# A change to a kernel

A Trainium2 kernel in Tile for eight cores. Each change is traced through the code before it is run; then its result is given, and at the end why.

## The inputs

From the reference program:

~~~python
kernel_name = 'mk_decoder_preln_d1_seqx_r2_2489bd'
~~~

The reference program's inputs, by name, type and shape, before any split over the cores:

~~~text
x: bfloat16 [8, 100, 512]
ctx_1024: bfloat16 [8, 722, 512]
L0_attn_Wi: bfloat16 [512, 512]
L0_attn_bi: bfloat16 [512]
L0_attn_Wg: bfloat16 [512, 512]
L0_attn_bg: bfloat16 [512]
L0_attn_Wo: bfloat16 [512, 512]
L0_attn_bo: bfloat16 [512]
L0_xattn_gamma_media: bfloat16 [512]
L0_xattn_beta_media: bfloat16 [512]
L0_xattn_gamma_lat: bfloat16 [512]
L0_xattn_beta_lat: bfloat16 [512]
L0_xattn_Wq: bfloat16 [512, 1024]
L0_xattn_bq: bfloat16 [1024]
L0_xattn_Wkv: bfloat16 [512, 2048]
L0_xattn_bkv: bfloat16 [2048]
L0_xattn_Wo: bfloat16 [1024, 512]
L0_xattn_bo: bfloat16 [512]
L0_ffn_Wr: bfloat16 [512, 8]
L0_ffn_br: bfloat16 [8]
L0_ffn_W1: bfloat16 [8, 512, 2048]
L0_ffn_W2: bfloat16 [8, 2048, 512]
~~~

## The kernel

This version passes the check below. Parts that the changes do not touch are left out, as marked.

~~~python
import numpy as np
import concourse.bass as bass
import concourse.tile as tile
from concourse.libnrt import PhysicalAddress, get_dma_mask_from_physical
from concourse.replica_groups import logical_to_physical_core_id
from concourse import mybir
BF = mybir.dt.bfloat16
F32 = mybir.dt.float32
U32 = mybir.dt.uint32
A = mybir.AluOpType
AF = mybir.ActivationFunctionType
X = mybir.AxisListType.X
ALL = ("core_a", "core_b", "hbm")
EPS = 1e-5
T, D, M, H, DH, FF, E = 100, 512, 722, 8, 128, 2048, 8
CAP = 128
def input_shard_spec():
    return {
        "x": (ALL, None, None),
        "ctx_1024": (ALL, None, None),
        "L0_ffn_W1": (("core_b", "hbm"), None, None),
        "L0_ffn_W2": (("core_b", "hbm"), None, None),
    }
def kernel(tc, ins, outs):
# ... lines 25 to 50 left out
    ):
        cnt = [0]
        def big(tag):
            cnt[0] += 1
            return psb.tile([128, 512], F32, name=f"{tag}{cnt[0]}", tag=tag)
        def mm():
            cnt[0] += 1
            return psm.tile([128, 512], F32, name=f"mm{cnt[0]}", tag="mm")
        def mmb():
            cnt[0] += 1
            return psm.tile([128, 1024], BF, name=f"mb{cnt[0]}", tag="mm")
        def W(shape, name, dt=BF):
            return wp.tile(shape, dt, name=name)
        def S(shape, name, dt=F32):
            return sp.tile(shape, dt, name=name)
        early_cm = tc.sbuf_pool(name="early", bufs=1)
        ep = early_cm.__enter__()
        def EW(shape, name, dt=BF):
            return ep.tile(shape, dt, name=name)
        man_cm = tc.manual_schedule(engines={mybir.EngineType.PE, mybir.EngineType.DVE, mybir.EngineType.Activation, mybir.EngineType.SP, mybir.EngineType.Pool})
        man_cm.__enter__()
        def load(dst, src):
            nc.sync.dma_start(out=dst, in_=src)
        def row(n):
            return ins[n][:].unsqueeze(0)
        def cols(n, d0, sz):
            return ins[n][d0:d0 + sz * 128].rearrange("(c p) -> c p", p=128)
# ... lines 78 to 102 left out
        def small(dst, src):
            nc.gpsimd.dma_start(out=dst, in_=src)
# ... lines 105 to 130 left out
        idb = cbt[:, 0:128]
        tri = cbt[:, 128:256]
        iota1 = cbt[:, 256:512]
        idf = cft[:, 0:128]
        iota8 = cft[:, 128:136]
        colid = cft[:, 136:152]
        def more_small():
            small(rows[0:1, 1024:1536], row("L0_attn_bo"))
            small(prow_b[0:4, :], cols("L0_xattn_gamma_lat", 0, 4))
            small(prow_b[4:8, :], cols("L0_xattn_beta_lat", 0, 4))
            small(prow_b[8:16, :], cols("L0_xattn_bq", 0, 8))
            small(prow_b[16:24, :], cols("L0_xattn_bkv", 1024, 8))
            small(rows[0:1, 1536:2048], row("L0_xattn_bo"))
# ... lines 144 to 149 left out
        V = W([128, 7, H, 129], "V")
        onesd = W([128, 128], "onesd", F32)
        sende = S([T, 16], "sende", U32)
        def memsets():
            nc.gpsimd.memset(cT[:, :, M:768], 0.0)
            nc.gpsimd.memset(lnT[:, :, T:128], 0.0)
            nc.gpsimd.memset(V[:, :, :, 128:129], 1.0)
            nc.gpsimd.memset(onesd[:], -1.0 / D)
        nc.scalar.preload_act_table(AF.Exp)
        def warm(n):
            pw = mm()
            for _ in range(n):
                nc.tensor.matmul(pw[:], lhsT=ones[:], rhs=wz[:], start=True, stop=True)
        def ln_stats(src, name, k1=1.0, k2=EPS):
            st = S([T, 6], name + "_st")
            mv = S([T, 2], name + "_mv")
            r = S([T, 1], name + "_r")
            nc.vector.bn_stats(st[:], src)
            nc.vector.bn_aggr(mv[:], st[:])
            ve = S([T, 1], name + "_ve")
            nc.vector.tensor_scalar(ve[:], mv[:, 1:2], k1, k2, A.mult, A.add)
            nc.gpsimd.tensor_tensor(r[:], ve[:], nhalf[:T, 0:1], A.pow)
            return mv, r
        def normalize(dst, src, mv, r):
            nc.vector.tensor_scalar(dst, src, mv[:, 0:1], r[:], A.subtract, A.mult)
# ... lines 175 to 179 left out
        def media_bn(j):
            nc.vector.bn_stats(cst[:nrow[j], j, :], ctx_sb[:nrow[j], j, :])
        def media_aggr(j):
            nc.vector.bn_aggr(cmv[:nrow[j], j, :], cst[:nrow[j], j, :])
        def media_rstd(j0, j1):
            nc.vector.tensor_scalar(cve[:, j0:j1].unsqueeze(2), cmv[:, j0:j1, 1:2], EPS, None, A.add)
            nc.gpsimd.tensor_tensor(cr[:, j0:j1], cve[:, j0:j1], nhalf[:, j0:j1], A.pow)
        def media_norm(j0, j1):
            for j in range(j0, j1):
                rr = nrow[j]
                nc.vector.tensor_scalar(cn[:rr, j, :], ctx_sb[:rr, j, :], cmv[:rr, j, 0:1], cr[:rr, j:j + 1], A.subtract, A.mult)
        def media_T(j0, j1):
# ... lines 192 to 194 left out
            pts = [psb.tile([128, 1024], BF, name=f"mt{cnt[0]}{t}", tag=t) for t in ("sa", "sb")]
# ... lines 196 to 200 left out
            def evac():
                for c in range(4):
                    v = pts[c // 2][:, c % 2 * w:c % 2 * w + c1 - c0]
                    if c < 2:
                        nc.vector.tensor_scalar(cT[:, c, c0:c1], v, gm[:, c:c + 1], bm[:, c:c + 1], A.mult, A.add)
                    else:
                        nc.scalar.activation(cT[:, c, c0:c1], v, AF.Identity, bias=bm[:, c:c + 1], scale=gm[:, c:c + 1])
            return evac
        def transpose_act(src):
            pt = mmb()
            for c in range(4):
                nc.tensor.transpose(pt[:, c * T:(c + 1) * T], src[:, c * 128:(c + 1) * 128], idb[:T, :T])
            return pt
        def vblock(j, n):
            rr = nrow[j]
            p = mm()
            for dc in range(4):
                lh = cT[:, dc, j * 128:j * 128 + rr] if j < 6 else lnT[:, dc, 0:T]
                nc.tensor.matmul(p[:rr, :], lhsT=lh, rhs=wv[:, dc, n * 512:(n + 1) * 512], start=(dc == 0), stop=(dc == 3))
            nc.scalar.copy(V[:rr, j, n * 4:n * 4 + 4, 0:128], p[:rr, :].rearrange("p (h d) -> p h d", h=4))
        xnT = S([128, 4, T], "xnT", BF)
        def proj(wt, bias_off):
            p = mm()
            for c in range(4):
                for dc in range(4):
                    nc.tensor.matmul(p[:, c * T:(c + 1) * T], lhsT=wt[:, dc, c * 128:(c + 1) * 128], rhs=xnT[:, dc, :], start=(dc == 0), stop=False)
                nc.tensor.matmul(p[:, c * T:(c + 1) * T], lhsT=rows[:, bias_off + c * 128:bias_off + (c + 1) * 128], rhs=ones[:, 0:T], start=False, stop=True)
            return p
# ... lines 229 to 285 left out
        for c in range(4):
            nc.tensor.matmul(po1[:T, :], lhsT=hT[:, c, :], rhs=woT[:, c, :], start=(c == 0), stop=False)
        nc.tensor.matmul(po1[:T, :], lhsT=ones[:, 0:T], rhs=bo2, start=False, stop=True)
        x1 = S([T, D], "x1")
        nc.vector.scalar_tensor_tensor(x1[:], po1[:T, :], -0.5, x_sb[:], A.mult, A.add)
# ... lines 291 to 293 left out
        pb_ = mmb()
        nc.tensor.transpose(pb_[:, 0:24], prow_b[:], idb[:24, :24])
        vblock(5, 0)
        pcol_b = W([128, 24], "pcol_b", F32)
# ... lines 298 to 305 left out
        for c in range(4):
            nc.tensor.transpose(ptl[c // 2][:, c % 2 * T:(c % 2 + 1) * T], ln[:, c * 128:(c + 1) * 128], idb[:T, :T])
        for c in range(4):
            src = ptl[c // 2][:, c % 2 * T:(c % 2 + 1) * T]
            if c < 2:
                nc.vector.tensor_scalar(lnT[:, c, 0:T], src, gl[:, c:c + 1], bl[:, c:c + 1], A.mult, A.add)
            else:
                nc.scalar.activation(lnT[:, c, 0:T], src, AF.Identity, bias=bl[:, c:c + 1], scale=gl[:, c:c + 1])
        vblock(4, 1)
        qT = S([128, H, T], "qT", BF)
        def qhalf(hh):
            p = mm()
            for k in range(4):
                h = hh * 4 + k
                for dc in range(4):
                    nc.tensor.matmul(p[:, k * T:(k + 1) * T], lhsT=wq[:, dc, h * 128:(h + 1) * 128], rhs=lnT[:, dc, 0:T], start=(dc == 0), stop=(dc == 3))
            nc.vector.scalar_tensor_tensor(qT[:, hh * 4:hh * 4 + 4, :], p[:, 0:400].rearrange("p (k t) -> p k t", k=4), DH ** -0.5, bqs[:, hh * 4:hh * 4 + 4].unsqueeze(2).to_broadcast([128, 4, T]), A.mult, A.add)
        us = {}
        def u_head(h):
            p = mm()
            for dc in range(4):
                nc.tensor.matmul(p[:, dc * T:(dc + 1) * T], lhsT=wkT[:, h, dc * 128:(dc + 1) * 128], rhs=qT[:, h, :], start=True, stop=True)
            u = rp.tile([128, 4, T], BF, name=f"u{h}", tag="u", bufs=3)
            nc.vector.tensor_copy(u[:], p[:, 0:400].rearrange("p (c t) -> p c t", c=4))
            us[h] = u
        Ps = {}
        def sim_head(h):
            ps = [big("sa"), big("sb")]
            P = rp.tile([128, 7, T], BF, name=f"P{h}", tag="P", bufs=3)
            for g, (c0, c1) in enumerate(((0, 4), (4, 7))):
                for c in range(c0, c1):
                    for dc in range(4):
                        lh = cT[:, dc, c * 128:(c + 1) * 128] if c < 6 else lnT[:, dc, :]
                        nc.tensor.matmul(ps[g][:, (c - c0) * T:(c - c0 + 1) * T], lhsT=lh, rhs=us[h][:, dc, :], start=(dc == 0), stop=(dc == 3))
                v = ps[g][:, 0:(c1 - c0) * T]
                nc.vector.tensor_scalar(v, v, 60.0, -60.0, A.min, A.max)
                nc.scalar.activation(P[:, c0:c1, :].rearrange("p c t -> p (c t)"), v, AF.Exp)
            Ps[h] = P
# ... lines 344 to 347 left out
        def av_head(h):
# ... lines 349 to 355 left out
            if k == 1:
# ... lines 357 to 360 left out
                ob = rp.tile([T, 2, 128], BF, name=f"ob{hp}", tag="ob", bufs=2)
                nc.vector.tensor_tensor(ob[:], pvv[:, :, 0:128], rz.to_broadcast([T, 2, 128]), A.mult)
                obs[hp] = ob
        def attention_flag():
            okz = S([T, H], "okz")
            nc.gpsimd.tensor_scalar(okz[:], rzt[:], 1e-26, None, A.is_ge)
            okw = S([T, H], "okw")
            nc.gpsimd.tensor_scalar(okw[:], rzt[:], 1e16, None, A.is_le)
            nc.gpsimd.tensor_tensor(okz[:], okz[:], okw[:], A.mult)
            nc.gpsimd.tensor_scalar(sende[:, 8:16], okz[:], -1.0, 1.0, A.mult, A.add)
        def ot_pair(hp):
            pt = mmb()
            for k in range(2):
                nc.tensor.transpose(pt[:, k * T:(k + 1) * T], obs[hp][:, k, :], idb[:T, :T])
            nc.vector.tensor_tensor(oT[:, hp * 2:hp * 2 + 2, :], pt[:, 0:200].rearrange("p (k t) -> p k t", k=2), bv[:, hp * 2:hp * 2 + 2].unsqueeze(2).to_broadcast([128, 2, T]), A.add)
        qhalf(0)
        vblock(5, 1)
# ... lines 378 to 383 left out
        x1p = [S([T, D], "x1hi", BF), S([T, D], "x1lo", BF)]
        nc.gpsimd.tensor_copy(x1p[0][:], x1[:])
        nc.gpsimd.tensor_tensor(x1p[1][:], x1[:], x1p[0][:], A.subtract)
        wrf = W([128, 4, E], "wrf", F32)
        nc.gpsimd.tensor_copy(wrf[:], wr_b[:])
        brf = W([128, E], "brf", F32)
        nc.gpsimd.tensor_copy(brf[:], br_b[:])
        wrc = W([128, 4, E], "wrc", F32)
        XS = [slice(0, 128), slice(128, 256), slice(256, 512)]
        allx = [W([T, 8, XS[n].stop - XS[n].start], f"allx{n}") for n in range(3)]
        def allx_chunk(c, b):
            n, o = min(c, 2), (128 if c == 3 else 0)
            return allx[n][:, bass.ds(half * 4 + b, 1), o:o + 128].rearrange("p o d -> p (o d)")
        alle = W([T, 8, 16], "alle", U32)
        cc_cm = tc.collective(replica_groups=[list(range(8))], shared_outs=[a[:] for a in allx] + [alle[:]], sems=4)
        cc = cc_cm.__enter__()
        for h in range(1, 8):
            if h + 1 < 8:
                u_head(h + 1)
            sim_head(h)
            av_head(h - 1)
            if h >= 4 and h % 2 == 0:
                ot_pair(h // 2 - 2)
            if h == 3:
                pidv = nc.vector.partition_id()
            if h == 5:
                pm_ = mm()
                for c in range(4):
                    nc.tensor.matmul(pm_[:, 0:E], lhsT=onesd[:], rhs=wrf[:, c, :], start=(c == 0), stop=(c == 3))
                nc.vector.tensor_tensor(wrc[:], wrf[:], pm_[:, 0:E].unsqueeze(1).to_broadcast([128, 4, E]), A.add)
        px2 = [mm(), mm()]
        C2 = [slice(0, 256), slice(256, 512)]
        def out_proj(n, hs, last=False):
            for h in hs:
                nc.tensor.matmul(px2[n][:T, 0:256], lhsT=oT[:, h, :], rhs=wxo[:, h, C2[n]], start=False, stop=last and h == H - 1)
        for n in range(2):
            nc.tensor.matmul(px2[n][:T, 0:256], lhsT=ones[:, 0:T], rhs=rows[:, 1536 + n * 256:1792 + n * 256], start=True, stop=False)
        for n in range(2):
            for part in x1p:
                nc.tensor.matmul(px2[n][:T, 0:256], lhsT=idb[:T, :T], rhs=part[:, C2[n]], start=False, stop=False)
        ot_pair(2)
        av_head(7)
# ... lines 426 to 429 left out
        for n in range(2):
            out_proj(n, range(6, 8), True)
        x2 = S([T, D], "x2")
        st2 = S([T, 2, 6], "st2")
        nc.scalar.copy(x2[:, C2[0]], px2[0][:T, 0:256])
        nc.vector.tensor_copy(x2[:, C2[1]], px2[1][:T, 0:256])
        for n in range(2):
# ... lines 437 to 441 left out
        r = S([T, 1], "ln2_r")
        nc.gpsimd.tensor_tensor(r[:], ve[:], nhalf[:T, 0:1], A.pow)
        warm(1)
        ptf = [mm(), mm()]
        for c in range(4):
            nc.tensor.transpose(ptf[c // 2][:, c % 2 * T:(c % 2 + 1) * T], x2[:, c * 128:(c + 1) * 128], idf[:T, :T])
        x3T = S([128, 4, T], "x3T")
        for n in range(2):
            nc.scalar.copy(x3T[:, n * 2:n * 2 + 2, :], ptf[n][:, 0:2 * T].rearrange("p (c t) -> p c t", c=2))
        send = [S([T, XS[n].stop - XS[n].start], f"send{n}", BF) for n in range(3)]
        nmr = S([T, 1], "nmr")
        nc.gpsimd.tensor_scalar(nmr[:], mv[:, 0:1], r[:], -1.0, A.mult, A.mult)
        for n in range(3):
            nc.scalar.activation(send[n][:], x2[:, XS[n]], AF.Identity, bias=nmr[:], scale=r[:])
        inc = [None] * 4
        pr = mm()
        for c in range(4):
            nc.tensor.matmul(pr[:T, 0:E], lhsT=x3T[:, c, :], rhs=wrc[:, c, :], start=(c == 0), stop=(c == 3))
        zc = S([T, E], "zc")
        nc.vector.scalar_tensor_tensor(zc[:], pr[:T, 0:E], r[:], brf[:T], A.mult, A.add)
        nc.vector.tensor_scalar(zc[:], zc[:], 16.6355, None, A.min)
        mx = S([T, 8], "mx")
        nc.vector.max(mx[:], zc[:])
        nc.vector.max_index(sende[:, 0:8], mx[:], zc[:])
        inc[3] = cc.remote_dma_broadcast_einops(alle[:], sende[:], remote_sem=cc.sems[3], repeat="R p f -> S p R f")
        for n in range(3):
            inc[n] = cc.remote_dma_broadcast_einops(allx[n][:], send[n][:], remote_sem=cc.sems[n], repeat="R p f -> S p R f")
        prob = S([T, 1], "prob")
        nc.scalar.activation(prob[:], mx[:, 0:1], AF.Tanh, scale=0.5)
        nc.scalar.preload_act_table(AF.Gelu)
        warm(8)
        cc.wait_inc(cc.sems[3], inc[3], acquire=[alle[:]])
        for n in range(3):
            cc.wait_inc(cc.sems[n], inc[n], acquire=[allx[n][:]])
        cc_cm.__exit__(None, None, None)
        early_cm.__exit__(None, None, None)
        late_cm = tc.sbuf_pool(name="late", bufs=1, reuse_waits="tile")
        lp = late_cm.__enter__()
        def L(shape, name, dt=F32):
            return lp.tile(shape, dt, name=name)
        mo = S([T, 2, 4], "mo", BF)
        al4 = alle[:, bass.ds(pidv // 4 * 4, 4), 0:1].rearrange("p b o -> p o b")
        nc.vector.tensor_tensor(mo[:], al4.to_broadcast([T, 2, 4]), owt[:T, 0:2].unsqueeze(2).to_broadcast([T, 2, 4]), A.is_equal)
        pn = mm()
        for b in range(4):
            nc.tensor.matmul(pn[:, 0:2], lhsT=ones[:T, :], rhs=mo[:, :, b], start=(b == 0), stop=(b == 3))
        pc = mm()
        pcv = pc[:T, 0:8].rearrange("p (k b) -> p k b", k=2)
        nc.tensor.matmul(pcv, lhsT=tri[:T, :T], rhs=mo[:], start=True, stop=False, skip_group_check=True)
        for b in range(3):
            nc.tensor.matmul(pcv[:, :, b + 1:4], lhsT=ones[:T, 0:T], rhs=mo[:, :, b:b + 1].to_broadcast([T, 2, 3 - b]), start=False, stop=(b == 2), skip_group_check=True)
        nk = S([128, 2], "nk", mybir.dt.int32)
        nc.vector.tensor_scalar(nk[:], pn[:, 0:2], 1.0, float(CAP), A.max, A.min)
        key = S([T, 2, 4], "key")
        nc.vector.scalar_tensor_tensor(key[:], pcv, 1.0, mo[:], A.add, A.mult)
        hh_ = L([128, 2, 16, CAP], "hh", BF)
        yT = L([128, 8, CAP], "yT", BF)
        nc.gpsimd.memset(yT[:], 0.0)
        here = L([32, 2], "here", BF)
        nc.gpsimd.memset(here[:], 0.0)
        here_all = L([32, 8, 2], "here_all", BF)
        fall0 = L([T, 8, 256], "fall0", BF)
        fall1 = L([T, 8, 256], "fall1", BF)
        nc.gpsimd.memset(fall0[:], 0.0)
        nc.gpsimd.memset(fall1[:], 0.0)
        Pm = L([T, 4, 2, CAP], "Pm", BF)
        for b in range(4):
            for k in range(2):
                nc.vector.tensor_scalar(Pm[:, b, k, :], iota1[:T, 0:CAP], key[:, k, b:b + 1], None, A.is_equal)
        eid = S([T, 1], "eid")
        nc.vector.tensor_copy(eid[:], sende[:, 0:1])
        nc.vector.tensor_scalar(prob[:], prob[:], 0.5, 0.5, A.mult, A.add)
        me = S([T, E], "me", BF)
        nc.vector.tensor_scalar(me[:], iota8[:T], eid[:], None, A.is_equal)
        pwl = mm()
        for _ in range(3):
            nc.tensor.matmul(pwl[:, 0:512], lhsT=ones[:], rhs=w1[:, 0, 0, 0:512], start=True, stop=True)
        pe_n = [nc.tensor.shape_register(k) for k in range(2)]
        act_n = [nc.scalar.shape_register(k) for k in range(2)]
        act_y = [nc.scalar.shape_register(2 + k) for k in range(2)]
        for k in range(2):
            n_act = nc.values_load(nk[0:1, k:k + 1], engines=[mybir.EngineType.Activation], min_val=1, max_val=CAP, skip_runtime_bounds_check_because="the vector engine clamps the count")
            nc.scalar.move_shape([act_n[k]], [[(1, n_act), (CAP, 4)]])
            nc.scalar.move_shape([act_y[k]], [[(1, n_act)]])
        xg = L([128, 4, 2 * CAP], "xg", BF)
        def pe_count(k):
            n_pe = nc.values_load(nk[0:1, k:k + 1], engines=[mybir.EngineType.PE], min_val=1, max_val=CAP, skip_runtime_bounds_check_because="the vector engine clamps the count")
            nc.tensor.move_shape([pe_n[k]], [[(1, n_pe)]])
        pe_count(0)
        pxg = [[mm()], [mm()], [mm()], [big("sa"), big("sb")]]
        for c, b in [(c, b) for b in range(4) for c in (0, 1)] + [(c, b) for c in (2, 3) for b in range(4)]:
            for k, p in enumerate(pxg[c]):
                kv = slice(0, 2) if len(pxg[c]) == 1 else slice(k, k + 1)
                nc.tensor.matmul(p[:, 0:256 // len(pxg[c])], lhsT=allx_chunk(c, b), rhs=Pm[:, b, kv, :], start=(b == 0), stop=(b == 3))
        nc.vector.tensor_copy(xg[:, 0, :], pxg[0][0][:, 0:256])
        nc.scalar.copy(xg[:, 1, :], pxg[1][0][:, 0:256])
        nc.vector.tensor_copy(xg[:, 2, :], pxg[2][0][:, 0:256])
        nc.scalar.copy(xg[:, 3, 0:CAP], pxg[3][0][:, 0:CAP])
        nc.vector.tensor_copy(xg[:, 3, CAP:], pxg[3][1][:, 0:CAP])
        rt = S([T, 8], "rt")
        nc.vector.tensor_copy(rt[:], alle[:, :, 0:1].rearrange("p b o -> p (b o)"))
        bad = S([T, 8, 8], "bad", BF)
        nc.vector.tensor_copy(bad[:], alle[:, :, 8:16])
        mall = S([T, E, 8], "mall", BF)
        nc.vector.tensor_tensor(mall[:], rt[:].unsqueeze(1).to_broadcast([T, E, 8]), iota8[:T].unsqueeze(2).to_broadcast([T, E, 8]), A.is_equal)
        msel = S([T, E, 8], "msel")
        nc.vector.tensor_tensor(msel[:], mall[:], owt[:T, 10:18].unsqueeze(1).to_broadcast([T, E, 8]), A.mult)
        mred = S([T, E], "mred")
        nc.vector.tensor_reduce(mred[:], msel[:], X, A.add)
        mredb = S([T, E], "mredb", BF)
        nc.vector.tensor_copy(mredb[:], mred[:])
        def ffn1(k, whole):
            for f4 in range(4):
                p = mm()
                for i, dc in [(i, dc) for dc in range(4) for i in range(4)] if k == f4 == 0 else [(i, dc) for i in range(4) for dc in range(4)]:
                    f = f4 * 4 + i
                    o = p[:, i * CAP:(i + 1) * CAP]
                    v = xg[:, dc, k * CAP:(k + 1) * CAP]
                    if not whole:
                        o, v = o.shape_from_register(pe_n[k]), v.shape_from_register(pe_n[k])
                    nc.tensor.matmul(o, lhsT=w1[:, k, dc, f * 128:(f + 1) * 128], rhs=v, start=(dc == 0 and (i == 0 or not k == f4 == 0)), stop=(dc == 3), skip_group_check=(k == f4 == 0))
                o = hh_[:, k, f4 * 4:f4 * 4 + 4, :]
                v = p[:].rearrange("p (k s) -> p k s", k=4)
                if not whole:
                    o, v = o.shape_from_register(act_n[k]), v.shape_from_register(act_n[k])
                nc.scalar.activation(o, v, AF.Gelu)
        ffn1(0, False)
        pe_count(1)
        pf = big("sa")
        nc.tensor.matmul(pf[:, 0:64], lhsT=ones[:T, :], rhs=mall[:].rearrange("p e b -> p (e b)"), start=True, stop=True)
        nc.tensor.matmul(pf[:, 64:128], lhsT=ones[:T, :], rhs=bad[:], start=True, stop=True)
        nload = S([128, 16], "nload")
        nc.vector.tensor_reduce(nload[:], pf[:, 0:64].rearrange("p (g b) -> p g b", b=4), X, A.add)
        nmax = S([128, 2], "nmax")
        nc.vector.tensor_reduce(nmax[:, 0:1], nload[:], X, A.max)
        nc.vector.tensor_reduce(nmax[:, 1:2], pf[:, 64:128], X, A.max)
        nc.vector.tensor_scalar(nmax[:, 0:1], nmax[:, 0:1], CAP + 0.5, None, A.is_gt)
        flagi = S([128, 1], "flagi", mybir.dt.int32)
        nc.vector.tensor_scalar(flagi[:], nmax[:, 1:2], 0.5, nmax[:, 0:1], A.is_gt, A.max)
        pa = big("sb")
        nc.tensor.matmul(pa[:T, 0:E], lhsT=tri[:T, :T], rhs=me[:], start=True, stop=False)
        nc.tensor.matmul(pa[:T, 0:E], lhsT=ones[:T, 0:T], rhs=mredb[:], start=False, stop=True)
        mslot = S([T, E], "mslot")
        nc.vector.tensor_tensor(mslot[:], pa[:T, 0:E], me[:], A.mult)
        slot = S([T, 1], "slot")
        nc.vector.tensor_reduce(slot[:], mslot[:], X, A.add)
        kk = S([T, 1], "kk")
        ok = S([T, 1], "ok")
        nc.vector.tensor_scalar(ok[:], slot[:], float(CAP), None, A.is_lt)
        nc.vector.scalar_tensor_tensor(kk[:], eid[:], float(CAP), slot[:], A.mult, A.add)
        nc.vector.scalar_tensor_tensor(kk[:], kk[:], 1.0, ok[:], A.add, A.mult)
        nc.vector.tensor_scalar(kk[:], kk[:], 1.0, None, A.subtract)
        ffn1(1, False)
        ALLR = [list(range(8))]
        UNITS = [(c, k) for c in range(4) for k in range(2)]
        C4 = [slice(c * 128, (c + 1) * 128) for c in range(4)]
        y_sb = {u: L([128, 128], f"y{u[0]}{u[1]}", BF) for u in UNITS}
        ally = {u: L([128, 4, 128], f"ally{u[0]}{u[1]}", BF) for u in UNITS}
        FC = [slice(0, 256), slice(256, 384), slice(384, 512)]
        fin = [L([T, FC[n].stop - FC[n].start], f"fin{n}", BF) for n in range(3)]
        fall = [fall0[:], fall1[:, :, 0:128], fall1[:, :, 128:256]]
        def phys(arm, rank):
            return logical_to_physical_core_id(arm.logical - arm.logical % 8 + rank, arm.node_id_4)
        def address(arm, rank):
            return PhysicalAddress.from_phys(phys(arm, rank), node_id=arm.node_id_4)
        def engines(arm, rank):
            mask = get_dma_mask_from_physical(int(arm) % 128, phys(arm, rank))
            return [e for e in range(16) if mask >> e & 1]
        with tc.collective(replica_groups=ALLR, shared_outs=[ally[u][:] for u in UNITS] + [fall0[:], fall1[:], here_all[:]], sems=9) as cc:
            told = cc.remote_dma_broadcast_einops(here_all[:], here[:], remote_sem=cc.sems[8], repeat="R p f -> S p R f")
            cc.wait_inc(cc.sems[8], told, acquire=[here_all[:]])
            def sem_of(u):
                return cc.sems[u[0] + u[1] if u[0] == 3 else u[0]]
            def second(u):
                c, k = u
                i = UNITS.index(u)
                p = mm()
                o = p[:, 0:CAP].shape_from_register(pe_n[k])
                for f in range(16):
                    nc.tensor.matmul(o, lhsT=w2[:, k, f, C4[c]], rhs=hh_[:, k, f, :].shape_from_register(pe_n[k]), start=(f == 0), stop=(f == 15))
                nc.scalar.activation(yT[:, i, :].shape_from_register(act_y[k]), p[:, 0:CAP].shape_from_register(act_y[k]), AF.Copy)
            def send_back(u):
                i = UNITS.index(u)
                cnt[0] += 1
                pt = psb.tile([128, 1024], BF, name=f"yt{cnt[0]}", tag=("sa", "sb")[i % 2])
                nc.tensor.transpose(pt[:, 0:128], yT[:, i, :], idb)
                nc.vector.tensor_copy(y_sb[u][:], pt[:, 0:128])
            def send_all():
                for arm in tc.SwitchCoreId([mybir.EngineType.Pool]):
                    me_ = arm.logical % 8
                    ranks = range(me_ // 4 * 4, me_ // 4 * 4 + 4)
                    free = set(range(16))
                    masks = []
                    for r_ in ranks:
                        mine = [e for e in engines(arm, r_) if e in free][:4]
                        assert len(mine) == 4
                        free -= set(mine)
                        masks.append(sum(1 << e for e in mine))
                    for u in UNITS:
                        moves = []
                        for r_, mask in zip(ranks, masks):
                            pa_ = address(arm, r_)
                            moves.append(bass.RemoteDMATransfer(dma_engine_mask=mask, src=bass.Src(y_sb[u][:]), dst=bass.Dst(ally[u][:, me_ % 4, :], rid=pa_.rid, pnc=pa_.pnc, write_sem=sem_of(u).sem)))
                        cc.remote_dma_fused(moves)
                    pa_ = address(arm, 0)
                    for n in range(3):
                        cc.remote_dma(fall[n][:, arm.logical % 8, :], fin[n][:], remote_sem=cc.sems[5 + n], pid=pa_.pnc, routing_id=pa_.rid, dma_engine_mask=sum(1 << e for e in engines(arm, 0)))
                    if arm.logical % 8 == 0:
                        at = {phys(arm, r_): r_ for r_ in range(8)}
                        total = sum(get_dma_mask_from_physical(p_, int(arm) % 128).bit_count() for p_ in at)
                        for n in range(3):
                            cc.wait_inc(cc.sems[5 + n], total, acquire=[fall[n]])
            pz = [None] * 3
            def combine(c):
                n, o = max(0, c - 1), (128 if c == 1 else 0)
                if o == 0:
                    pz[n] = mm()
                if c < 3:
                    cc.wait_inc(cc.sems[c], 32, acquire=[ally[c, 0][:], ally[c, 1][:]])
                for k in range(2):
                    if c == 3:
                        cc.wait_inc(cc.sems[3 + k], 16, acquire=[ally[c, k][:]])
                    for e2 in range(4):
                        nc.tensor.matmul(pz[n][:T, o:o + 128], lhsT=U[:, e2 * 2 + k, :], rhs=ally[c, k][:, e2, :], start=(k == 0 and e2 == 0), stop=(k == 1 and e2 == 3))
            def finish(n):
                w = FC[n].stop - FC[n].start
                nc.vector.scalar_tensor_tensor(fin[n][:], pz[n][:T, 0:w], prob[:], x2[:, FC[n]], A.mult, A.add)
            def store(n):
                if n == 0:
                    nc.sync.dma_start(out=outs[0][:, :, 0:256].rearrange("r p f -> p r f"), in_=fall0[:])
                else:
                    nc.sync.dma_start(out=outs[0][:, :, 256:512].rearrange("r p f -> p r f"), in_=fall1[:])
            for ui, u in enumerate(UNITS):
                second(u)
                if ui == 1:
                    pk = big("sb")
                    nc.tensor.matmul(pk[:, 0:T], lhsT=kk[:].to_broadcast([T, 128]), rhs=idf[:T, :T], start=True, stop=True)
                    kr = S([128, T], "kr")
                    nc.vector.tensor_copy(kr[:], pk[:, 0:T])
                    U = L([128, E, T], "U", BF)
                if ui >= 1:
                    send_back(UNITS[ui - 1])
                    if ui < 5:
                        for i in range(2 * ui - 2, 2 * ui):
                            nc.vector.tensor_scalar(U[:, i, :], kr[:], colid[:, i:i + 1], None, A.is_equal)
            combine(0)
            send_back(UNITS[7])
# ... lines 689 to 693 left out
            store(1)
        flag = nc.values_load(flagi[0:1, 0:1], min_val=0, max_val=1)
        with tc.If(flag > 0), tc.sbuf_pool(name="gen", bufs=1) as gp:
            def G(shape, name, dt=F32):
                return gp.tile(shape, dt, name=name)
            ghere = G([32, 8, 2], "ghere", BF)
            nc.gpsimd.tensor_copy(ghere[:], here_all[:])
            gmx = G([T, 3], "gmx")
            gmn = G([T, 1], "gmn")
            gP = G([T, 896], "gP", BF)
            for h in range(H):
# ... lines 705 to 707 left out
                for g, src, s0, s1, p0, b0 in pieces:
                    for dc in range(4):
                        nc.tensor.matmul(ps[g][:T, b0:b0 + s1 - s0], lhsT=us[h][:, dc, :], rhs=src[:, dc, s0:s1], start=(dc == 0), stop=(dc == 3))
                for i, (g, src, s0, s1, p0, b0) in enumerate(pieces):
                    nc.vector.tensor_reduce(gmx[:, i:i + 1], ps[g][:T, b0:b0 + s1 - s0], X, A.max)
                nc.vector.tensor_reduce(gmn[:], gmx[:], X, A.max)
# ... lines 714 to 717 left out
                for c in range(7):
                    nc.tensor.transpose(pt[:nrow[c], c * T:(c + 1) * T], gP[:, c * 128:c * 128 + nrow[c]], idb[:T, :T])
                P = rp.tile([128, 7, T], BF, name=f"gP{h}", tag="P", bufs=3)
                for c in range(7):
# ... lines 722 to 726 left out
            px = mm()
            nc.tensor.matmul(px[:T, :], lhsT=ones[:, 0:T], rhs=rows[:, 1536:2048], start=True, stop=False)
            nc.tensor.matmul(px[:T, :], lhsT=idf[:T, :T], rhs=x1[:], start=False, stop=False)
            for h in range(H):
                nc.tensor.matmul(px[:T, :], lhsT=oT[:, h, :], rhs=wxo[:, h, :], start=False, stop=(h == H - 1))
            nc.scalar.copy(x2[:], px[:T, :])
            gmv, gr = ln_stats(x2[:], "gln")
            gsend = G([T, D], "gsend", BF)
            normalize(gsend[:], x2[:], gmv, gr)
            ptf = mm()
            for c in range(4):
                nc.tensor.transpose(ptf[:, c * T:(c + 1) * T], x2[:, c * 128:(c + 1) * 128], idf[:T, :T])
            nc.scalar.copy(x3T[:], ptf[:, 0:400].rearrange("p (c t) -> p c t", c=4))
            pr = mm()
            for c in range(4):
                nc.tensor.matmul(pr[:T, 0:E], lhsT=x3T[:, c, :], rhs=wrc[:, c, :], start=(c == 0), stop=(c == 3))
            nc.vector.scalar_tensor_tensor(zc[:], pr[:T, 0:E], gr[:], brf[:T], A.mult, A.add)
            nc.vector.tensor_scalar(zc[:], zc[:], 16.6355, None, A.min)
            nc.vector.max(mx[:], zc[:])
            nc.vector.max_index(sende[:, 0:8], mx[:], zc[:])
            nc.vector.tensor_copy(eid[:], sende[:, 0:1])
            nc.scalar.activation(prob[:], mx[:, 0:1], AF.Tanh, scale=0.5)
            nc.vector.tensor_scalar(prob[:], prob[:], 0.5, 0.5, A.mult, A.add)
            nc.vector.tensor_scalar(me[:], iota8[:T], eid[:], None, A.is_equal)
            with tc.collective(replica_groups=ALLR, shared_outs=[a[:] for a in allx] + [alle[:]], sems=1) as cg:
                n_in = 0
                for n in range(3):
                    n_in += cg.remote_dma_broadcast_einops(allx[n][:], gsend[:, XS[n]], remote_sem=cg.sems[0], repeat="R p f -> S p R f")
                n_in += cg.remote_dma_broadcast_einops(alle[:], sende[:], remote_sem=cg.sems[0], repeat="R p f -> S p R f")
                cg.wait_inc(cg.sems[0], n_in, acquire=[a[:] for a in allx] + [alle[:]])
            al4 = alle[:, bass.ds(pidv // 4 * 4, 4), 0:1].rearrange("p b o -> p o b")
            nc.vector.tensor_tensor(mo[:], al4.to_broadcast([T, 2, 4]), owt[:T, 0:2].unsqueeze(2).to_broadcast([T, 2, 4]), A.is_equal)
            pc = mm()
            pcv = pc[:T, 0:8].rearrange("p (k b) -> p k b", k=2)
            nc.tensor.matmul(pcv, lhsT=tri[:T, :T], rhs=mo[:], start=True, stop=False, skip_group_check=True)
            for b in range(3):
                nc.tensor.matmul(pcv[:, :, b + 1:4], lhsT=ones[:T, 0:T], rhs=mo[:, :, b:b + 1].to_broadcast([T, 2, 3 - b]), start=False, stop=(b == 2), skip_group_check=True)
            gpos = G([T, 2, 4], "gpos")
            nc.vector.tensor_copy(gpos[:], pcv)
            nc.vector.tensor_copy(rt[:], alle[:, :, 0:1].rearrange("p b o -> p (b o)"))
            nc.vector.tensor_tensor(mall[:], rt[:].unsqueeze(1).to_broadcast([T, E, 8]), iota8[:T].unsqueeze(2).to_broadcast([T, E, 8]), A.is_equal)
            nc.vector.tensor_tensor(msel[:], mall[:], owt[:T, 10:18].unsqueeze(1).to_broadcast([T, E, 8]), A.mult)
            nc.vector.tensor_reduce(mred[:], msel[:], X, A.add)
            nc.vector.tensor_copy(mredb[:], mred[:])
            pa = mm()
            nc.tensor.matmul(pa[:T, 0:E], lhsT=tri[:T, :T], rhs=me[:], start=True, stop=False)
            nc.tensor.matmul(pa[:T, 0:E], lhsT=ones[:T, 0:T], rhs=mredb[:], start=False, stop=True)
            nc.vector.tensor_tensor(mslot[:], pa[:T, 0:E], me[:], A.mult)
            nc.vector.tensor_reduce(slot[:], mslot[:], X, A.add)
            gacc = G([T, D], "gacc")
            nc.vector.memset(gacc[:], 0.0)
            gok = G([T, 1], "gok")
            gsl = G([T, 1], "gsl")
            gy = [G([128, D], f"gy{k}", BF) for k in range(2)]
            gally = G([128, 8, D], "gally", BF)
            for rnd in range(4):
                base = float(rnd * CAP)
                nc.vector.tensor_scalar(key[:], gpos[:], 1.0 - base, None, A.add)
                nc.vector.tensor_tensor(key[:], key[:], mo[:], A.mult)
                for b in range(4):
                    for k in range(2):
                        nc.vector.tensor_scalar(Pm[:, b, k, :], iota1[:T, 0:CAP], key[:, k, b:b + 1], None, A.is_equal)
                for c in range(4):
                    p = mm()
                    for b in range(4):
                        nc.tensor.matmul(p[:, 0:256], lhsT=allx_chunk(c, b), rhs=Pm[:, b, :, :], start=(b == 0), stop=(b == 3))
                    nc.vector.tensor_copy(xg[:, c, :], p[:, 0:256])
                for k in range(2):
                    ffn1(k, True)
                    p = mm()
                    for f in range(16):
                        nc.tensor.matmul(p[:], lhsT=hh_[:, k, f, :], rhs=w2[:, k, f, :], start=(f == 0), stop=(f == 15))
                    nc.vector.tensor_copy(gy[k][:], p[:])
                nc.vector.tensor_scalar(gsl[:], slot[:], -base, None, A.add)
                nc.vector.tensor_scalar(ok[:], gsl[:], float(CAP), None, A.is_lt)
                nc.vector.tensor_scalar(gok[:], gsl[:], 0.0, None, A.is_ge)
                nc.vector.tensor_tensor(ok[:], ok[:], gok[:], A.mult)
                nc.vector.scalar_tensor_tensor(kk[:], eid[:], float(CAP), gsl[:], A.mult, A.add)
                nc.vector.scalar_tensor_tensor(kk[:], kk[:], 1.0, ok[:], A.add, A.mult)
                nc.vector.tensor_scalar(kk[:], kk[:], 1.0, None, A.subtract)
                pk = mm()
                nc.tensor.matmul(pk[:, 0:T], lhsT=kk[:].to_broadcast([T, 128]), rhs=idf[:T, :T], start=True, stop=True)
                nc.vector.tensor_copy(kr[:], pk[:, 0:T])
                for i in range(E):
                    nc.vector.tensor_scalar(U[:, i, :], kr[:], colid[:, i:i + 1], None, A.is_equal)
                for k in range(2):
                    with tc.collective(replica_groups=ALLR, shared_outs=[gally[:]], sems=1) as cg:
                        n_in = cg.remote_dma_broadcast_einops(gally[:], gy[k][:], remote_sem=cg.sems[0], repeat="R p f -> S p R f")
                        cg.wait_inc(cg.sems[0], n_in, acquire=[gally[:]])
                    p = mm()
                    for e2 in range(4):
                        nc.tensor.matmul(p[:T, :], lhsT=U[:, e2 * 2 + k, :], rhs=gally[:, bass.ds(half * 4 + e2, 1), :].rearrange("p o d -> p (o d)"), start=(e2 == 0), stop=(e2 == 3))
                    nc.vector.tensor_tensor(gacc[:], gacc[:], p[:T, :], A.add)
            gfin = G([T, D], "gfin", BF)
            nc.vector.scalar_tensor_tensor(gfin[:], gacc[:], prob[:], x2[:], A.mult, A.add)
            with tc.collective(replica_groups=ALLR, shared_outs=[a[:] for a in allx], sems=1) as cg:
                n_in = 0
                for n in range(3):
                    n_in += cg.remote_dma_broadcast_einops(allx[n][:], gfin[:, XS[n]], remote_sem=cg.sems[0], repeat="R p f -> S p R f")
                cg.wait_inc(cg.sems[0], n_in, acquire=[a[:] for a in allx])
            for n in range(3):
                nc.sync.dma_start(out=outs[0][:, :, XS[n]].rearrange("r p f -> p r f"), in_=allx[n][:])
        late_cm.__exit__(None, None, None)
        man_cm.__exit__(None, None, None)
~~~

## The check

Each version is built for the chip and then run in the instruction-level simulator with its race detector on. The run must end, and the outputs must be finite and agree with the reference within bounds. A version can fail by a data race, a semaphore race, a deadlock, NaN or inf, wrong values, a read of memory that it has not written, or a refusal by the build. The simulator fills memory that was never written with NaN and refuses most reads of bytes that still belong to an earlier tile. Tile gives a tile its slot at its first write; tiles of one tag take their slots in the order in which the code first writes them, while other ready work may be reordered; a deadlock over slots is found when the kernel is built. The race detector takes semaphore waits and drains, with what follows from them, as order. Queue order serves between TensorE's matmuls and transposes, except in the row-tile case below; on another engine it does not order a compute instruction's write after an earlier compute instruction's read, whatever the distance. It also counts as data races, when nothing orders them, two engines on one PSUM bank and 32-partition quadrant, reads included; two matmuls from different row tiles of one tiling mode into one bank and quadrant; and two Pool instructions in which different Q7 cores both read or both write the same 16 partitions, the cores being counted from each operand's start partition. A wait on an engine's compute instruction covers its earlier compute instructions. Most reads of SBUF or PSUM bytes last written under another tensor's name are refused, padding included.

## Change 1, to the kernel above

~~~diff
--- before.py
+++ after.py
@@ -390,12 +390,14 @@
         nc.gpsimd.tensor_copy(brf[:], br_b[:])
         wrc = W([128, 4, E], "wrc", F32)
         XS = [slice(0, 128), slice(128, 256), slice(256, 512)]
-        allx = [W([T, 8, XS[n].stop - XS[n].start], f"allx{n}") for n in range(3)]
+        allx = [W([128, 8, XS[n].stop - XS[n].start], f"allx{n}") for n in range(3)]
+        for n in range(3):
+            nc.gpsimd.memset(allx[n][96:128], 0.0)
         def allx_chunk(c, b):
             n, o = min(c, 2), (128 if c == 3 else 0)
             return allx[n][:, bass.ds(half * 4 + b, 1), o:o + 128].rearrange("p o d -> p (o d)")
         alle = W([T, 8, 16], "alle", U32)
-        cc_cm = tc.collective(replica_groups=[list(range(8))], shared_outs=[a[:] for a in allx] + [alle[:]], sems=4)
+        cc_cm = tc.collective(replica_groups=[list(range(8))], shared_outs=[a[:T] for a in allx] + [alle[:]], sems=4)
         cc = cc_cm.__enter__()
         for h in range(1, 8):
             if h + 1 < 8:
@@ -465,14 +467,14 @@
         nc.vector.max_index(sende[:, 0:8], mx[:], zc[:])
         inc[3] = cc.remote_dma_broadcast_einops(alle[:], sende[:], remote_sem=cc.sems[3], repeat="R p f -> S p R f")
         for n in range(3):
-            inc[n] = cc.remote_dma_broadcast_einops(allx[n][:], send[n][:], remote_sem=cc.sems[n], repeat="R p f -> S p R f")
+            inc[n] = cc.remote_dma_broadcast_einops(allx[n][:T], send[n][:], remote_sem=cc.sems[n], repeat="R p f -> S p R f")
         prob = S([T, 1], "prob")
         nc.scalar.activation(prob[:], mx[:, 0:1], AF.Tanh, scale=0.5)
         nc.scalar.preload_act_table(AF.Gelu)
         warm(8)
         cc.wait_inc(cc.sems[3], inc[3], acquire=[alle[:]])
         for n in range(3):
-            cc.wait_inc(cc.sems[n], inc[n], acquire=[allx[n][:]])
+            cc.wait_inc(cc.sems[n], inc[n], acquire=[allx[n][:T]])
         cc_cm.__exit__(None, None, None)
         early_cm.__exit__(None, None, None)
         late_cm = tc.sbuf_pool(name="late", bufs=1, reuse_waits="tile")
@@ -496,6 +498,8 @@
         nc.vector.scalar_tensor_tensor(key[:], pcv, 1.0, mo[:], A.add, A.mult)
         hh_ = L([128, 2, 16, CAP], "hh", BF)
         yT = L([128, 8, CAP], "yT", BF)
+        Pm = L([128, 4, 2, CAP], "Pm", BF)
+        nc.gpsimd.memset(Pm[96:128], 0.0)
         nc.gpsimd.memset(yT[:], 0.0)
         here = L([32, 2], "here", BF)
         nc.gpsimd.memset(here[:], 0.0)
@@ -504,10 +508,9 @@
         fall1 = L([T, 8, 256], "fall1", BF)
         nc.gpsimd.memset(fall0[:], 0.0)
         nc.gpsimd.memset(fall1[:], 0.0)
-        Pm = L([T, 4, 2, CAP], "Pm", BF)
         for b in range(4):
             for k in range(2):
-                nc.vector.tensor_scalar(Pm[:, b, k, :], iota1[:T, 0:CAP], key[:, k, b:b + 1], None, A.is_equal)
+                nc.vector.tensor_scalar(Pm[:T, b, k, :], iota1[:T, 0:CAP], key[:, k, b:b + 1], None, A.is_equal)
         eid = S([T, 1], "eid")
         nc.vector.tensor_copy(eid[:], sende[:, 0:1])
         nc.vector.tensor_scalar(prob[:], prob[:], 0.5, 0.5, A.mult, A.add)
@@ -523,21 +526,29 @@
             n_act = nc.values_load(nk[0:1, k:k + 1], engines=[mybir.EngineType.Activation], min_val=1, max_val=CAP, skip_runtime_bounds_check_because="the vector engine clamps the count")
             nc.scalar.move_shape([act_n[k]], [[(1, n_act), (CAP, 4)]])
             nc.scalar.move_shape([act_y[k]], [[(1, n_act)]])
+        dve_n = [nc.vector.shape_register(k) for k in range(2)]
+        for k in range(2):
+            n_dve = nc.values_load(nk[0:1, k:k + 1], engines=[mybir.EngineType.DVE], min_val=1, max_val=CAP, skip_runtime_bounds_check_because="the vector engine clamps the count")
+            nc.vector.move_shape([dve_n[k]], [[(1, n_dve)]])
         xg = L([128, 4, 2 * CAP], "xg", BF)
         def pe_count(k):
             n_pe = nc.values_load(nk[0:1, k:k + 1], engines=[mybir.EngineType.PE], min_val=1, max_val=CAP, skip_runtime_bounds_check_because="the vector engine clamps the count")
             nc.tensor.move_shape([pe_n[k]], [[(1, n_pe)]])
         pe_count(0)
+        pe_count(1)
         pxg = [[mm()], [mm()], [mm()], [big("sa"), big("sb")]]
         for c, b in [(c, b) for b in range(4) for c in (0, 1)] + [(c, b) for c in (2, 3) for b in range(4)]:
-            for k, p in enumerate(pxg[c]):
-                kv = slice(0, 2) if len(pxg[c]) == 1 else slice(k, k + 1)
-                nc.tensor.matmul(p[:, 0:256 // len(pxg[c])], lhsT=allx_chunk(c, b), rhs=Pm[:, b, kv, :], start=(b == 0), stop=(b == 3))
-        nc.vector.tensor_copy(xg[:, 0, :], pxg[0][0][:, 0:256])
-        nc.scalar.copy(xg[:, 1, :], pxg[1][0][:, 0:256])
-        nc.vector.tensor_copy(xg[:, 2, :], pxg[2][0][:, 0:256])
-        nc.scalar.copy(xg[:, 3, 0:CAP], pxg[3][0][:, 0:CAP])
-        nc.vector.tensor_copy(xg[:, 3, CAP:], pxg[3][1][:, 0:CAP])
+            for k in range(2):
+                one = len(pxg[c]) == 1
+                o = pxg[c][0][:, k * CAP:(k + 1) * CAP] if one else pxg[c][k][:, 0:CAP]
+                nc.tensor.matmul(o.shape_from_register(pe_n[k]), lhsT=allx_chunk(c, b), rhs=Pm[:, b, k, :].shape_from_register(pe_n[k]), start=(b == 0 and (k == 0 or not one)), stop=(b == 3), skip_group_check=True)
+        for c, k, on_act in ((0, 0, False), (0, 1, False), (1, 0, True), (1, 1, True), (2, 0, False), (2, 1, True), (3, 0, True), (3, 1, False)):
+            o = pxg[c][0][:, k * CAP:(k + 1) * CAP] if len(pxg[c]) == 1 else pxg[c][k][:, 0:CAP]
+            v = xg[:, c, k * CAP:(k + 1) * CAP]
+            if on_act:
+                nc.scalar.activation(v.shape_from_register(act_y[k]), o.shape_from_register(act_y[k]), AF.Copy)
+            else:
+                nc.vector.tensor_copy(v.shape_from_register(dve_n[k]), o.shape_from_register(dve_n[k]))
         rt = S([T, 8], "rt")
         nc.vector.tensor_copy(rt[:], alle[:, :, 0:1].rearrange("p b o -> p (b o)"))
         bad = S([T, 8, 8], "bad", BF)
@@ -566,7 +577,6 @@
                     o, v = o.shape_from_register(act_n[k]), v.shape_from_register(act_n[k])
                 nc.scalar.activation(o, v, AF.Gelu)
         ffn1(0, False)
-        pe_count(1)
         pf = big("sa")
         nc.tensor.matmul(pf[:, 0:64], lhsT=ones[:T, :], rhs=mall[:].rearrange("p e b -> p (e b)"), start=True, stop=True)
         nc.tensor.matmul(pf[:, 64:128], lhsT=ones[:T, :], rhs=bad[:], start=True, stop=True)
@@ -588,9 +598,11 @@
         kk = S([T, 1], "kk")
         ok = S([T, 1], "ok")
         nc.vector.tensor_scalar(ok[:], slot[:], float(CAP), None, A.is_lt)
-        nc.vector.scalar_tensor_tensor(kk[:], eid[:], float(CAP), slot[:], A.mult, A.add)
-        nc.vector.scalar_tensor_tensor(kk[:], kk[:], 1.0, ok[:], A.add, A.mult)
-        nc.vector.tensor_scalar(kk[:], kk[:], 1.0, None, A.subtract)
+        kh = S([T, 1], "kh", BF)
+        kl = S([T, 1], "kl", BF)
+        nc.vector.scalar_tensor_tensor(kh[:], eid[:], float(CAP), ok[:], A.mult, A.mult)
+        nc.vector.scalar_tensor_tensor(kk[:], slot[:], 1.0, ok[:], A.add, A.mult)
+        nc.vector.tensor_scalar(kl[:], kk[:], 1.0, None, A.subtract)
         ffn1(1, False)
         ALLR = [list(range(8))]
         UNITS = [(c, k) for c in range(4) for k in range(2)]
@@ -675,7 +687,8 @@
                 second(u)
                 if ui == 1:
                     pk = big("sb")
-                    nc.tensor.matmul(pk[:, 0:T], lhsT=kk[:].to_broadcast([T, 128]), rhs=idf[:T, :T], start=True, stop=True)
+                    for part in (kh, kl):
+                        nc.tensor.matmul(pk[:, 0:T], lhsT=part[:].to_broadcast([T, 128]), rhs=idb[:T, :T], start=(part is kh), stop=(part is kl))
                     kr = S([128, T], "kr")
                     nc.vector.tensor_copy(kr[:], pk[:, 0:T])
                     U = L([128, E, T], "U", BF)
@@ -748,12 +761,12 @@
             nc.scalar.activation(prob[:], mx[:, 0:1], AF.Tanh, scale=0.5)
             nc.vector.tensor_scalar(prob[:], prob[:], 0.5, 0.5, A.mult, A.add)
             nc.vector.tensor_scalar(me[:], iota8[:T], eid[:], None, A.is_equal)
-            with tc.collective(replica_groups=ALLR, shared_outs=[a[:] for a in allx] + [alle[:]], sems=1) as cg:
+            with tc.collective(replica_groups=ALLR, shared_outs=[a[:T] for a in allx] + [alle[:]], sems=1) as cg:
                 n_in = 0
                 for n in range(3):
-                    n_in += cg.remote_dma_broadcast_einops(allx[n][:], gsend[:, XS[n]], remote_sem=cg.sems[0], repeat="R p f -> S p R f")
+                    n_in += cg.remote_dma_broadcast_einops(allx[n][:T], gsend[:, XS[n]], remote_sem=cg.sems[0], repeat="R p f -> S p R f")
                 n_in += cg.remote_dma_broadcast_einops(alle[:], sende[:], remote_sem=cg.sems[0], repeat="R p f -> S p R f")
-                cg.wait_inc(cg.sems[0], n_in, acquire=[a[:] for a in allx] + [alle[:]])
+                cg.wait_inc(cg.sems[0], n_in, acquire=[a[:T] for a in allx] + [alle[:]])
             al4 = alle[:, bass.ds(pidv // 4 * 4, 4), 0:1].rearrange("p b o -> p o b")
             nc.vector.tensor_tensor(mo[:], al4.to_broadcast([T, 2, 4]), owt[:T, 0:2].unsqueeze(2).to_broadcast([T, 2, 4]), A.is_equal)
             pc = mm()
@@ -785,7 +798,7 @@
                 nc.vector.tensor_tensor(key[:], key[:], mo[:], A.mult)
                 for b in range(4):
                     for k in range(2):
-                        nc.vector.tensor_scalar(Pm[:, b, k, :], iota1[:T, 0:CAP], key[:, k, b:b + 1], None, A.is_equal)
+                        nc.vector.tensor_scalar(Pm[:T, b, k, :], iota1[:T, 0:CAP], key[:, k, b:b + 1], None, A.is_equal)
                 for c in range(4):
                     p = mm()
                     for b in range(4):
@@ -819,12 +832,12 @@
                     nc.vector.tensor_tensor(gacc[:], gacc[:], p[:T, :], A.add)
             gfin = G([T, D], "gfin", BF)
             nc.vector.scalar_tensor_tensor(gfin[:], gacc[:], prob[:], x2[:], A.mult, A.add)
-            with tc.collective(replica_groups=ALLR, shared_outs=[a[:] for a in allx], sems=1) as cg:
+            with tc.collective(replica_groups=ALLR, shared_outs=[a[:T] for a in allx], sems=1) as cg:
                 n_in = 0
                 for n in range(3):
-                    n_in += cg.remote_dma_broadcast_einops(allx[n][:], gfin[:, XS[n]], remote_sem=cg.sems[0], repeat="R p f -> S p R f")
-                cg.wait_inc(cg.sems[0], n_in, acquire=[a[:] for a in allx])
+                    n_in += cg.remote_dma_broadcast_einops(allx[n][:T], gfin[:, XS[n]], remote_sem=cg.sems[0], repeat="R p f -> S p R f")
+                cg.wait_inc(cg.sems[0], n_in, acquire=[a[:T] for a in allx])
             for n in range(3):
-                nc.sync.dma_start(out=outs[0][:, :, XS[n]].rearrange("r p f -> p r f"), in_=allx[n][:])
+                nc.sync.dma_start(out=outs[0][:, :, XS[n]].rearrange("r p f -> p r f"), in_=allx[n][:T])
         late_cm.__exit__(None, None, None)
         man_cm.__exit__(None, None, None)
~~~

### Trace

1. The hunks in order.
 a. `allx` grows from T=100 to 128 partitions. Pool memsets rows 96:128, and `shared_outs` takes `a[:T]`.
 b. The sends and `acquire` use `allx[n][:T]`.
 c. `Pm` becomes [128,4,2,CAP], is created earlier, and Pool zeroes rows 96:128.
 d. The DVE `Pm` builds write `[:T]`.
 e. DVE gets shape registers `dve_n`, loaded from `nk`. `pe_count(1)` moves up.
 f. The gather matmuls are split by k and shaped by `pe_n[k]`. The evacuations are shaped by `act_y` or `dve_n`.
 g. The old `pe_count(1)` goes.
 h. `kk` is split into bf16 `kh` and `kl`, and `pk` becomes two bf16 matmuls with `idb`.
 i. The general path uses `[:T]` for `allx` and `Pm`.

2. Rows of `allx`. `allx_chunk` now gives lhsT all 128 partitions. Rows 0..99 come from the remote DMAs. Rows 100..127 come only from `nc.gpsimd.memset(allx[n][96:128], 0.0)`, under the same name. Rows 96..99 are written by both. Could a peer's data land before the local memset and be zeroed? The collective is entered after the memsets, and its `shared_outs` slice `a[:T]` contains rows 96..99, so the memset is an earlier access of the region opened to peers. The printed `fall0` has the same shape of dependency: a Pool memset, then a collective listing `fall0[:]`. The dependency is visible to Tile, and it covers the overlap.

3. Reads of `allx`. The waits `cc.wait_inc(cc.sems[n], inc[n], acquire=[allx[n][:T]])` cover the DMA rows. The memset rows are an ordinary Pool-to-PE dependency. The DMA source is `send[n]` with T partitions and the destination now has T as well, so `R p f -> S p R f` still matches. The increments come from the returned `inc[n]`, so no constant is out of step. Partition 96 is a quadrant start, and a Pool memset into SBUF is legal.

4. `Pm`. Pool writes rows 96..127, then DVE writes rows 0..99 for eight (b,k) pairs. First trip b=0,k=0: `Pm[:T,0,0,:]`, [100,128], from `iota1[:T]` and `key[:,0,0:1]`. Last trip b=3,k=1. Can DVE write rows 0..95 before the bytes of the closed `early` pool are released, now that Pool is the first writer? Each DVE write includes rows 96..99, which the memset wrote, so each one follows the memset and thus the tile's first write. Rows 100..127 stay zero. The contraction over 128 adds 0·0 there, finite, so the sums equal those over 100 rows.

5. Pool cores. Counted from the start partition, core 0 takes 96..111 of these memsets. Does another Pool instruction touch the same bytes through another core? No other printed Pool compute instruction writes `allx` or `Pm`. Old `early` bytes under `Pm` belong to tiles whose release the late tile waits for.

6. Shape registers. `nk` is written by DVE, clamped to 1..128, and read by `values_load` on PE, Activation and now DVE. Is the DVE load of its own engine's result ordered? Tile tracks sequencers as separate processors and puts in the wait. `flagi`, also a DVE result, is loaded later with no `engines` limit. All three engines get the same n for each k. `pe_count(1)` comes after `nk` and before its first user, the k=1 gather matmul, and its register stays valid for `ffn1(1, False)` and `second`. The Trainium skill does not describe shape registers beyond DMA. The printed ACT and PE uses have the same one-dimensional `(1, n)` form, and nothing printed forbids it on DVE.

7. The gather groups. For c=0, pair (0,0): k=0 has start=True and clears the bank's bits, writing columns 0..n0-1. k=1 has start=False and writes 128..128+n1-1, where the bits are clear. Could it accumulate onto old data? The PSUM page says `first_mm` clears the entire 2 KiB bank over the written quadrants, and that a later matmul without it overwrites where bits are clear. The outputs span all 128 partitions, so all four quadrants are cleared. b=1 and b=2 add in both column ranges; b=3 has stop for both. c=1 interleaves in another bank. c=2 repeats the pattern. For c=3 each k has its own bank, `sa` or `sb`, and its own start at b=0. Columns are disjoint, PE order holds, and `skip_group_check=True` covers the shared bank. The first-write order of `mm` tiles stays c=0,1,2, with `sa` and `sb` after.

8. Evacuation. c=0 is all DVE and c=1 all ACT. For c=2, `(2, 0, False), (2, 1, True)` puts DVE on columns 0..127 and ACT on 128..255 of one bank. Is that two engines reading one bank and quadrant at once? The same hazard exists for disjoint columns, so the columns do not excuse it. Both slices belong to the one tensor `pxg[2][0]`, and Tile serializes any same-bank pair of two engines within a tensor. The wait costs time and closes the collision. c=3 uses separate banks.

9. Unwritten columns. With n0=30, say, `xg[:,c,30:128]` and the PSUM columns beyond are never written. Who reads them? `ffn1(k, False)` shapes `v` by `pe_n[k]`, so it reads exactly 30 columns. Gelu reads n columns through `act_n`. `second` reads n of `hh_`. `yT` was fully zeroed before its transpose. The general path reads whole `xg`, but first copies `p[:, 0:256]` into all of it, from unshaped matmuls on full `Pm`. No unwritten column is read.

10. `kh` and `kl`. kh = eid·128·ok, at most 896, a multiple of 128, exact in bf16. kk = (slot+1)·ok, and kl = kk−1, from −1 to 127, exact too. For eid=7, slot=127, ok=1: 896+127=1023, as formerly. For ok=0: 0+(−1)=−1, as formerly. Neither matmul mixes fp32 with bf16, as both take `idb[:T,:T]`. Start is on `kh`, stop on `kl`, and PSUM adds in fp32. `part[:].to_broadcast([T, 128])` has column step 0, within the weight-load range. The general path rewrites fp32 `kk` and keeps its fp32 matmul with `idf`, so nothing there expects the old meaning.

11. General path. `Pm[:T]` rewrites leave the zero tail intact. The collectives list `a[:T]`, and the final store reads `allx[n][:T]`, 100 rows as the output needs. Space grows only by two one-column tiles, because extra partitions cost no bytes per partition.

12. Weighing. No certain fault was found. The riskiest new access is the ACT read of `pxg[2][0]` beside the DVE read of the same bank; Tile's within-tensor bank serialization closes it. Left over is builder acceptance of DVE shape registers and of a shaped matmul with a dynamic lhsT. The forecast is a pass.

Verdict before the run: it passes the check (chance of passing: 77 in 100).

### Result

The version passed the check.

## Why change 1 passed

A near version read memory that it had not written, or went out of bounds:

~~~text
concourse.bass_interp.WorkerFailure: Worker process crashed during simulation: 2 (exit code 1), 3 (exit code 1), 4 (exit code 1), 5 (exit code 1), 6 (exit code 1), 7 (exit code 1), 8 (exit code 1)
Worker 2 raised RuntimeError: Attempt to read data for psum tensor mm73_1137 (id: 77) accessed memory that's potentially conflicting with
- mm69_1036 (line 58, id: 73)
(The other workers' errors are in this exception's `raised`, and on stderr.)
~~~

From that version to this one:

~~~diff
--- before.py
+++ after.py
@@ -527,4 +527,8 @@
             nc.scalar.move_shape([act_n[k]], [[(1, n_act), (CAP, 4)]])
             nc.scalar.move_shape([act_y[k]], [[(1, n_act)]])
+        dve_n = [nc.vector.shape_register(k) for k in range(2)]
+        for k in range(2):
+            n_dve = nc.values_load(nk[0:1, k:k + 1], engines=[mybir.EngineType.DVE], min_val=1, max_val=CAP, skip_runtime_bounds_check_because="the vector engine clamps the count")
+            nc.vector.move_shape([dve_n[k]], [[(1, n_dve)]])
         xg = L([128, 4, 2 * CAP], "xg", BF)
         def pe_count(k):
@@ -539,9 +543,11 @@
                 o = pxg[c][0][:, k * CAP:(k + 1) * CAP] if one else pxg[c][k][:, 0:CAP]
                 nc.tensor.matmul(o.shape_from_register(pe_n[k]), lhsT=allx_chunk(c, b), rhs=Pm[:, b, k, :].shape_from_register(pe_n[k]), start=(b == 0 and (k == 0 or not one)), stop=(b == 3), skip_group_check=True)
-        nc.vector.tensor_copy(xg[:, 0, :], pxg[0][0][:, 0:256])
-        nc.scalar.copy(xg[:, 1, :], pxg[1][0][:, 0:256])
-        nc.vector.tensor_copy(xg[:, 2, :], pxg[2][0][:, 0:256])
-        nc.scalar.copy(xg[:, 3, 0:CAP], pxg[3][0][:, 0:CAP])
-        nc.vector.tensor_copy(xg[:, 3, CAP:], pxg[3][1][:, 0:CAP])
+        for c, k, on_act in ((0, 0, False), (0, 1, False), (1, 0, True), (1, 1, True), (2, 0, False), (2, 1, True), (3, 0, True), (3, 1, False)):
+            o = pxg[c][0][:, k * CAP:(k + 1) * CAP] if len(pxg[c]) == 1 else pxg[c][k][:, 0:CAP]
+            v = xg[:, c, k * CAP:(k + 1) * CAP]
+            if on_act:
+                nc.scalar.activation(v.shape_from_register(act_y[k]), o.shape_from_register(act_y[k]), AF.Copy)
+            else:
+                nc.vector.tensor_copy(v.shape_from_register(dve_n[k]), o.shape_from_register(dve_n[k]))
         rt = S([T, 8], "rt")
         nc.vector.tensor_copy(rt[:], alle[:, :, 0:1].rearrange("p b o -> p (b o)"))
~~~

The place most easily broken is the evacuation of the gather banks. Each gather matmul now writes only `o.shape_from_register(pe_n[k])`, so in each k half of `pxg` the columns from n_k to 127 are not written under the new tile's name. The passing version reads the same count: `nc.vector.tensor_copy(v.shape_from_register(dve_n[k]), o.shape_from_register(dve_n[k]))`, and `act_y[k]` on the Activation engine. All these registers are loaded from the same `nk[0:1, k:k + 1]`.

The near version had the shaped matmuls but kept whole-width reads such as `nc.vector.tensor_copy(xg[:, 0, :], pxg[0][0][:, 0:256])`. Its message says a read of `mm73_1137` conflicts with `mm69_1036`, an earlier tile of that memory. The message does not name the instruction, but the lines that differ from the passing version are only the DVE register loads and these evacuations, and of the tiles they read only `pxg[0][0]`, `pxg[1][0]` and `pxg[2][0]` come from `mm()`, so `mm73` is one of those three. The rule comes from the check: most reads of bytes last written under another tensor's name are refused.

Downstream, `ffn1(k, False)` reads `xg` with `v.shape_from_register(pe_n[k])`, so uncopied columns are not consumed, and the general path rewrites `xg` in full first. On a chip the whole-width copy would likely only have moved unused values; not run.

The trace in hindsight. The forecast was right. Steps 6 and 9 decide it: step 6 gives all three engines the same n for each k, and step 9 asks who reads the unwritten columns. Step 9 lists readers of `xg`, `hh_` and `yT` but does not name the evacuation, the PSUM reader that failed in the near version; step 12 ranks the bank shared by ACT and DVE as riskiest instead. Step 6 is false in "The printed ACT and PE uses have the same one-dimensional `(1, n)` form": `act_n` is `[[(1, n_act), (CAP, 4)]]`, two dimensions. The result settles, for build and simulator, the doubts over DVE shape registers and over a shaped matmul with a dynamic lhsT. Step 2's ordering of the memset against peers' writes rested on an inference about the collective, and this run reported no race.

To carry over. When matmuls are narrowed to a runtime count, check that each reader of those PSUM columns, the evacuation first, is narrowed by a register loaded from the same count, or that the columns beyond it were written under the same tile's name, since otherwise they still belong to an earlier tile or were never written.
